# A change to a kernel

A Trainium2 kernel in Tile. Each change is traced through the code before it is run; then its result is given, and at the end why.

## The inputs

From the reference program:

~~~python
kernel_name = 'mk_prb_d2_jaxref_r4_7aa8d6'
~~~

The reference program's inputs, by name, type and shape:

~~~text
L0_attn_x: float32 [2, 2048, 256]
L0_attn_w_qkv: float32 [256, 768]
L0_attn_w_out: float32 [256, 256]
L0_ffn_w1: float32 [1024, 256]
L0_ffn_b1: float32 [1024]
L0_ffn_w2: float32 [256, 1024]
L0_ffn_b2: float32 [256]
L1_attn_time_mix_k: float32 [256]
L1_attn_time_mix_v: float32 [256]
L1_attn_time_mix_r: float32 [256]
L1_attn_W_k: float32 [256, 256]
L1_attn_W_v: float32 [256, 256]
L1_attn_W_r: float32 [256, 256]
L1_attn_W_o: float32 [256, 256]
L1_attn_time_decay: float32 [256]
L1_attn_time_first: float32 [256]
L1_ffn_router: float32 [256, 8]
L1_ffn_experts_gate: float32 [8, 256, 128]
L1_ffn_experts_up: float32 [8, 256, 128]
L1_ffn_experts_down: float32 [8, 128, 256]
L1_ffn_shared_gate: float32 [256, 256]
L1_ffn_shared_up: float32 [256, 256]
L1_ffn_shared_down: float32 [256, 256]
~~~

## The kernel

This version passes the check below. Parts that the changes do not touch are left out, as marked.

~~~python
from collections import deque
from contextlib import ExitStack, nullcontext
import numpy as np
import concourse.bass as bass
import concourse.tile as tile
from concourse import bass_isa, mybir
from concourse._compat import with_exitstack
from concourse.masks import make_identity
F32 = mybir.dt.float32
F32R = mybir.dt.float32r
F16 = mybir.dt.float16
I32 = mybir.dt.int32
U32 = mybir.dt.uint32
AF = mybir.ActivationFunctionType
ALU = mybir.AluOpType
AX = mybir.AxisListType
PSUM = bass.MemoryType.PSUM
DRAM = bass.MemoryType.DRAM
B, T, C = 2, 2048, 256
NH, HD = 16, 16
HID = 1024
NE = 8
ED = 128
P = 128
CH = 512
NT = CH // P
NCHUNK = B * T // CH
CT = 256
N2 = CT // P
CPB = T // CH
VW = NH * 17 + 15
EPS = 1e-5
NEG = -3.0e38
BOUND = 31.0
LAG = 2
PACE = 800.0
MINSTEP = 60
YB = 2
MANUAL = "p"
UNIT = 900.0
DUE = 8000.0
EW = 20000.0
HOLD = 3500.0
LX = 1.0
AE = 8
AB = 4
OTE = "v"
HP = 1000
HM = 0
PVB = 1
PMB = 3
GROUPS = [(0, 4), (4, 7)]
BLOCKS = [(c, 0, NT) for c in range(NCHUNK - 1)] + [(NCHUNK - 1, 0, N2), (NCHUNK - 1, N2, N2)]
PEQ = mybir.EngineType.PE
SPQ = mybir.EngineType.SP
INPUTS = [
    "L0_attn_x", "L0_attn_w_qkv", "L0_attn_w_out", "L0_ffn_w1", "L0_ffn_b1", "L0_ffn_w2", "L0_ffn_b2",
    "L1_attn_time_mix_k", "L1_attn_time_mix_v", "L1_attn_time_mix_r", "L1_attn_W_k", "L1_attn_W_v",
    "L1_attn_W_r", "L1_attn_W_o", "L1_attn_time_decay", "L1_attn_time_first", "L1_ffn_router",
    "L1_ffn_experts_gate", "L1_ffn_experts_up", "L1_ffn_experts_down", "L1_ffn_shared_gate",
    "L1_ffn_shared_up", "L1_ffn_shared_down",
]
class Layer:
    def __init__(self, tc, io, out, ctx):
        self.tc, self.nc, self.io, self.out, self.ctx = tc, tc.nc, io, out, ctx
        self.V, self.S, self.G, self.PE = tc.nc.vector, tc.nc.scalar, tc.nc.gpsimd, tc.nc.tensor
        pool = lambda n, b, **k: ctx.enter_context(tc.tile_pool(name=n, bufs=b, **k))
        self.cp = pool("const", 1)
        self.sm = pool("small", 2)
        self.psS = pool("psS", 2, space=PSUM)
        self.psPV = pool("psPV", PVB, space=PSUM)
        self.psM = pool("psM", PMB, space=PSUM)
        self.dr = pool("dr", 1, space=DRAM)
        self.slots, self.clock = [0.0] * PMB, 0.0
    def mtile(self, name, dt=F32):
        n = CH if dt == F32 else 2 * CH
        self.slots[self.slots.index(min(self.slots))] = self.clock + HOLD
        return self.psM.tile([P, n], dt, tag="m", name=name)
    def const(self, name, shape, dt=F32):
        return self.cp.tile(shape, dt, tag=name, name=name)
    def setup(self):
        V, G, c, dr = self.V, self.G, self.const, self.dr
        self.id32 = c("id32", [P, P])
        make_identity(self.nc, self.id32)
        self.mhalf = c("mhalf", [P, NT])
        G.memset(self.mhalf, -0.5)
        self.iota = c("iota", [P, NE])
        G.iota(self.iota, pattern=[[1, NE]], base=0, channel_multiplier=0, allow_small_or_imprecise_dtypes=True)
        self.iot = c("iot", [P, 40])
        G.iota(self.iot, pattern=[[1, 40]], base=0, channel_multiplier=0, allow_small_or_imprecise_dtypes=True)
        self.sc = c("sc", [P, 40])
        self.nsc = 0
# ... lines 93 to 95 left out
        self.xd = [dr.tile([CH, 2 * C], F16, name=f"xd{k}") for k in range(NCHUNK)]
        self.rd = [dr.tile([CH, C], F32, name=f"rd{k}") for k in range(NCHUNK)]
        self.xnd = [dr.tile([CH, 2 * C], F16, name=f"xnd{k}") for k in range(NCHUNK)]
        self.x1d = [dr.tile([CH, C], F32, name=f"x1d{k}") for k in range(NCHUNK)]
        self.x2d = [dr.tile([CH, C], F32, name=f"x2d{k}") for k in range(NCHUNK)]
        self.cap = [CH * (b - a) for a, b in GROUPS]
        self.ntl = [-(-((2 * n + NE * (P - 1)) // P) // 2) * 2 for n in self.cap]
        self.xsd = [dr.tile([NE * (n + P), 2 * C], F16, name=f"xsd{k}") for k, n in enumerate(self.cap)]
        self.yd = [dr.tile([n * P, C], F32, name=f"yd{k}") for k, n in enumerate(self.ntl)]
    def col(self):
        self.nsc += 1
        return self.sc[:, self.nsc - 1 : self.nsc]
    def amax(self, i, src):
        V = self.V
        t = self.sm.tile([P, 1], F32, tag="am1", name="am1")
        V.tensor_reduce(t, src, AX.XY if len(src.shape) == 3 else AX.X, ALU.max, apply_absolute_value=True)
        V.tensor_tensor(self.am[:, i : i + 1], self.am[:, i : i + 1], t, ALU.max)
    def allmax(self, a, b):
        self.G.partition_all_reduce(self.amr[:, a:b], self.am[:, a:b], P, bass_isa.ReduceOp.absmax)
    def pow2(self, src):
        V = self.V
        e, r = self.col(), self.col()
        V.tensor_scalar(e, src, 1e-30, None, ALU.max)
        V.tensor_single_scalar(e.bitcast(I32), e.bitcast(I32), 0x7F800000, ALU.bitwise_and)
        V.reciprocal(r, e)
        return e, r
    def mulc(self, k, *xs):
        o = self.col()
        if len(xs) == 1:
            self.V.tensor_scalar(o, xs[0], k, None, ALU.mult)
        else:
            self.V.tensor_scalar(o, xs[0], xs[1], k, ALU.mult, ALU.mult)
            for x in xs[2:]:
                self.V.tensor_tensor(o, o, x, ALU.mult)
        return o
    def split(self, hi, lo, src, s, eng=None):
        if eng is self.S:
            self.S.activation(hi, src, AF.Copy, scale=s)
        elif eng is self.G:
            self.G.tensor_scalar(hi, src, s, 1.0, ALU.mult, ALU.mult)
        else:
            self.V.tensor_scalar(hi, src, s, None, ALU.mult)
        self.V.scalar_tensor_tensor(lo, src, s, hi, ALU.mult, ALU.subtract)
    def weights_a(self, st, p0):
        nc, V, S, G, PE, io, c = self.nc, self.V, self.S, self.G, self.PE, self.io, self.const
        w1 = st.tile([P, 8, C], F32, name="w1")
        nc.sync.dma_start(w1, io["L0_ffn_w1"].rearrange("(u p) d -> p u d", p=P))
        w2 = st.tile([P, 2, HID], F32, name="w2")
# ... lines 144 to 146 left out
        self.b2 = p0.tile([P, C], F32, name="b2")
        nc.sync.dma_start(self.b2, io["L0_ffn_b2"].partition_broadcast(P))
        wq = st.tile([P, 2, 3 * C], F32, name="wq")
        nc.sync.dma_start(wq, io["L0_attn_w_qkv"].rearrange("(u p) d -> p u d", p=P))
        id16 = st.tile([P, P], F16, name="id16")
        V.tensor_copy(id16, self.id32)
        s1 = st.tile([P, 8, C], F16, name="s1")
        S.activation(s1, w1, AF.Sign)
        s2 = st.tile([P, 2, HID], F16, name="s2")
        S.activation(s2, w2, AF.Sign)
        self.s1T = p0.tile([P, 2, HID], F16, name="s1T")
        self.s2T = p0.tile([P, 8, C], F16, name="s2T")
# ... lines 159 to 163 left out
        self.al1 = c("al1", [P, 8])
        V.tensor_reduce(self.al1, w1, AX.X, ALU.add, apply_absolute_value=True)
        V.tensor_scalar(self.al1, self.al1, 1.0 / C, None, ALU.mult)
        al2 = c("al2", [P, 2])
        V.tensor_reduce(al2, w2, AX.X, ALU.add, apply_absolute_value=True)
        self.amax(0, self.al1)
        self.amax(1, self.b1)
# ... lines 171 to 183 left out
        al2d = self.dr.tile([2, P], F32, name="al2d")
        nc.sync.dma_start(al2d.rearrange("u p -> p u"), al2)
        self.al2b = p0.tile([P, C], F32, name="al2b")
        nc.sync.dma_start(self.al2b, al2d.rearrange("u p -> (u p)").partition_broadcast(P))
        self.e0, self.r0 = self.pow2(self.amr[:, 2:3])
# ... lines 189 to 194 left out
    def weights_b(self, st):
        nc, V, S, G, PE, io, c = self.nc, self.V, self.S, self.G, self.PE, self.io, self.const
        wo = st.tile([P, 2, C], F32, name="wo")
# ... lines 198 to 200 left out
        self.fst = c("fst", [P, 2])
        for i, n in enumerate("kvr"):
            nc.sync.dma_start(self.tm[:, i, :], io[f"L1_attn_time_mix_{n}"].rearrange("(u p) -> p u", p=P))
        nc.sync.dma_start(self.dec, io["L1_attn_time_decay"].rearrange("(u p) -> p u", p=P))
        nc.sync.dma_start(self.fst, io["L1_attn_time_first"].rearrange("(u p) -> p u", p=P))
        W = {}
        for n in "kvro":
            W[n] = st.tile([P, 2, C], F32, name=f"W{n}")
# ... lines 209 to 211 left out
        gu = st.tile([P, NE + 2, 2, 2 * ED], F32, name="gu")
# ... lines 213 to 219 left out
        dn = st.tile([P, NE + 2, C], F32, name="dn")
# ... lines 221 to 225 left out
        om = self.sm.tile([P, 6], F32, tag="om", name="om")
# ... lines 227 to 280 left out
    def layernorm(self, x, xn, name):
        V, G, wk = self.V, self.G, self.sm
        n = x.shape[1]
        st = wk.tile([P, n, 6], F32, tag="lnst", name=f"st{name}")
        mv = wk.tile([P, n, 2], F32, tag="lnmv", name=f"mv{name}")
        rs = wk.tile([P, n], F32, tag="lnrs", name=f"rs{name}")
# ... lines 287 to 293 left out
    def halves(self, xhl, xn):
        self.S.copy(xhl[:, :, 0:C], xn)
        self.V.tensor_tensor(xhl[:, :, C:], xn, xhl[:, :, 0:C], ALU.subtract)
    def mm3(self, out, lh, ll, rh, rl, start, stop, **k):
        n = len(lh)
        seq = [(lh[i], rh[i]) for i in range(n)] + [(ll[i], rh[i]) for i in range(n)] + [(lh[i], rl[i]) for i in range(n)]
        for i, (a, b) in enumerate(seq):
            self.PE.matmul(out, a, b, start=start and i == 0, stop=stop and i == len(seq) - 1, **k)
    def prepare(self, c, xp):
        nc, V, G = self.nc, self.V, self.G
        x = xp.tile([P, NT, C], F32, tag="x", name=f"x{c}", bufs=3)
        nc.sync.dma_start(x, self.io["L0_attn_x"].flatten_outer_dims()[c * CH : (c + 1) * CH].rearrange("(t p) d -> p t d", p=P))
        xn = xp.tile([P, NT, C], F32, tag="xn", name=f"xn{c}", bufs=1)
        self.layernorm(x, xn, f"a{c}")
        xhl = xp.tile([P, NT, 2 * C], F16, tag="xhl", name=f"xhl{c}")
        self.halves(xhl, xn)
        xT = xp.tile([P, 4, CH], F16, tag="xT", name=f"xT{c}")
        for t in range(NT):
            nc.sync.dma_start_transpose(xT[:, :, t * P : (t + 1) * P], xhl[:, t])
        nc.sync.dma_start(self.xd[c].rearrange("(t p) d -> p t d", p=P), xhl)
        for t in range(NT):
            G.tensor_tensor(x[:, t], x[:, t], self.b2, ALU.add)
        self.s0[c] = (x, xT, xp.tile([P, 8, 2, CH], F16, tag="h", name=f"h{c}"))
    def ffn_in(self, c, u, xp):
        S, PE = self.S, self.PE
        _, xT, h = self.s0[c]
        if u % 2 == 0:
            self.psh = self.psS.tile([P, 2, CH], F32, tag="s", name=f"psh{c}_{u}")
        ps = self.psh[:, u % 2]
        for k in range(4):
            PE.matmul(ps, self.s1T[:, k % 2, u * P : (u + 1) * P], xT[:, k], start=k == 0, stop=k == 3)
        hf = xp.tile([P, CH], F32, tag="hf", name=f"hf{c}_{u}", bufs=3)
        S.activation(hf, ps, AF.Gelu, bias=self.b1[:, u : u + 1], scale=self.al1[:, u : u + 1])
        self.split(h[:, u, 0], h[:, u, 1], hf, self.sh, self.G)
    def ffn_out(self, c, t, xp):
        V, G, PE = self.V, self.G, self.PE
        x, _, h = self.s0[c]
        ps = self.mtile(f"psr{c}_{t}")[:, 0:C]
        for u in range(8):
            for hl in range(2):
                PE.matmul(ps, h[:, u, hl, t * P : (t + 1) * P], self.s2T[:, u], start=u == 0 and hl == 0, stop=u == 7 and hl == 1)
        r = xp.tile([P, C], F32, tag="r", name=f"r{c}_{t}")
        V.tensor_tensor(r, ps, self.al2b, ALU.mult)
        G.tensor_tensor(r, r, x[:, t], ALU.add)
        self.nc.sync.dma_start(self.rd[c][t * P : (t + 1) * P], r)
    def stageA(self, c):
        nc, V, S, G, PE, wk = self.nc, self.V, self.S, self.G, self.PE, self.wk
        i = c % CPB
        ex = self.exact
        SD = F32 if ex else F16
        npk = 1 if ex else 2
        kTs, vs = [], []
        qT = [wk.tile([P, npk, CH], SD, tag="qT", name=f"qT{c}_{g}", bufs=7) for g in range(4)]
        xTs = {}
        def load(t):
            xTs[t] = wk.tile([P, 4, P], F16, tag="xTa", name=f"xTa{c}_{t}", bufs=2)
            nc.sync.dma_start_transpose(xTs[t], self.xd[c][t * P : (t + 1) * P])
        load(0)
        yield 0, 0
        for t in range(NT):
            nm = f"{c}_{t}"
            if t + 1 < NT:
                load(t + 1)
            xT = xTs[t]
            kT = self.kv.tile([P, 4 * npk, P], SD, tag="kT", name=f"kT{nm}")
            v = self.kv.tile([P, VW], F32, tag="v", name=f"v{nm}")
# ... lines 360 to 364 left out
            w = lambda hl, a, b: [self.wq[:, hl, cc, a:b] for cc in range(2)]
            pv = self.mtile(f"psv{nm}")
            self.mm3(pv[:, 0:C], lh, ll, w(0, 2 * C, 3 * C), w(1, 2 * C, 3 * C), True, True)
            S.activation(vh[:, :, 0:16], pv[:, 0:C].rearrange("p (h e) -> p h e", e=16), AF.Copy, scale=self.wqu)
            yield 650, 0
            ps = self.mtile(f"psqk{nm}")
            self.mm3(ps, lh, ll, w(0, 0, 2 * C), w(1, 0, 2 * C), True, True)
            ra = wk.tile([P, CH], F32, tag="ra", name=f"ra{nm}", bufs=1)
            rb = wk.tile([P, CH], F32, tag="rb", name=f"rb{nm}", bufs=1)
            pos = i * NT + t
            tab = lambda k: self.cs[:, k, pos, :].rearrange("p (e t) -> p e t", t=2).unsqueeze(1).to_broadcast([P, 2 * NH, 8, 2])
            r4 = lambda x: x.rearrange("p (h e t) -> p h e t", e=8, t=2)
# ... lines 377 to 383 left out
            if ex:
                self.exact_rows(c, t, rq, rk, qT, kT, kTs)
            else:
                S.activation(rb, rot, AF.Square)
                n2 = self.sm.tile([P, 2 * NH], F32, tag="n2", name=f"n2{nm}")
                V.tensor_reduce(n2, rb.rearrange("p (h e) -> p h e", e=16), AX.X, ALU.add)
                kr = self.sm.tile([P, NH], F32, tag="kr", name=f"kr{nm}")
                G.partition_all_reduce(kr, n2[:, NH:], P, bass_isa.ReduceOp.max)
                qs, ks = self.qk[:, 0], self.qk[:, 1]
                dup = lambda x: x.unsqueeze(2).to_broadcast([P, NH, 2, 16])
                V.tensor_copy(ks[:, :, 0:64].rearrange("p h (r e) -> p h r e", r=2)[:, :, :, 0:16], dup(rk))
                V.tensor_tensor(ks[:, :, 16:32], rk, ks[:, :, 0:16], ALU.subtract)
                flat = lambda x: x.rearrange("p h e -> p (h e)")
                nc.sync.dma_start_transpose(kT, flat(ks))
                yield 0, 0
                V.tensor_scalar(qs[:, :, 0:32].rearrange("p h (r e) -> p h r e", r=2), dup(rq), 0.25, None, ALU.mult)
                V.scalar_tensor_tensor(qs[:, :, 32:48], rq, 0.25, qs[:, :, 0:16], ALU.mult, ALU.subtract)
                if pos > 0:
                    V.tensor_tensor(kr, kr, self.krun, ALU.max)
                self.krun = kr
                bd = self.sm.tile([P, NH], F32, tag="bd", name=f"bd{nm}")
                V.tensor_tensor(bd, n2[:, 0:NH], kr, ALU.add)
                V.tensor_tensor(self.bmax, self.bmax, bd, ALU.max)
                V.tensor_scalar(qs[:, :, 48:49], bd.unsqueeze(2), -0.125, None, ALU.mult)
                for g in range(4):
                    nc.sync.dma_start_transpose(qT[g][:, :, t * P : (t + 1) * P], flat(qs)[:, g * 256 : (g + 1) * 256])
            yield 0, 0
            kTs.append(kT)
            vs.append(v)
        self.kTs[c], self.vs[c], self.qTs[c] = kTs, vs, qT
    def exact_rows(self, c, t, rq, rk, qT, kT, kTs):
        V, S, PE, wk = self.V, self.S, self.PE, self.wk
        nm = f"{c}_{t}"
        st = self.qk.bitcast(F32)
        qs, ks = st[:, 0], st[:, 1]
        V.tensor_scalar(qs[:, :, 0:16], rq, 0.25, None, ALU.mult)
        V.memset(qs[:, :, 16:17], 0.0)
        V.tensor_copy(ks[:, :, 0:16], rk)
        def turn(src, dsts, w):
            ps = self.mtile(f"psx{nm}_{w}")
            for g in range(4):
                PE.transpose(ps[:, g * P : (g + 1) * P], src[:, 4 * g : 4 * g + 4, :].rearrange("p a b -> p (a b)"), self.id32)
            for g, dst in enumerate(dsts):
                V.tensor_copy(dst, ps[:, g * P : (g + 1) * P])
        q = [x[:, 0, t * P : (t + 1) * P] for x in qT]
        turn(qs, q, 0)
        turn(ks, [kT[:, g] for g in range(4)], 1)
        tiles = [x for cc in range(c - c % CPB, c) for x in self.kTs[cc]] + kTs + [kT]
        m = self.sm.tile([P, NH, CPB + 1], F32, tag="xm", name=f"xm{nm}")
        V.memset(m, NEG)
        for h in range(NH):
            g, r = h // 4, slice(32 * (h % 4), 32 * (h % 4) + 32)
            past = tiles[:-1]
            for n in range(0, len(past), 4):
                ps = self.mtile(f"psm{nm}_{h}_{n}")
                k = min(4, len(past) - n)
                for j in range(k):
                    PE.matmul(ps[:, j * P : (j + 1) * P], q[g][r], past[n + j][r, g, :], start=True, stop=True)
                V.tensor_reduce(m[:, h, n // 4 : n // 4 + 1], ps[:, 0 : k * P], AX.X, ALU.max)
            ps = self.mtile(f"psd{nm}_{h}")
            PE.matmul(ps[:, 0:P], q[g][r], kT[r, g, :], start=True, stop=True)
            ra = wk.tile([P, P], F32, tag="rb", name=f"xd{nm}_{h}", bufs=1)
            V.tensor_copy(ra, ps[:, 0:P])
            self.G.affine_select(ra, ra, pattern=[[-1, P]], compare_op=ALU.is_ge, fill=NEG, base=0, channel_multiplier=1)
            V.tensor_reduce(m[:, h, CPB : CPB + 1], ra, AX.X, ALU.max)
        V.tensor_reduce(qs[:, :, 16:17], m, AX.X, ALU.max)
        V.tensor_scalar(qs[:, :, 16:17], qs[:, :, 16:17], -1.0, None, ALU.mult)
        turn(qs, q, 2)
    def slot(self, b, nh):
        return b if nh == 2 else b % 2 * 2 + b // 2
    def scores(self, blk, g, j, a):
        V, S, G, PE, wk = self.V, self.S, self.G, self.PE, self.wk
        c, t0, nq = blk
        c0, f0 = c - c % CPB, (c % CPB) * NT + t0
        kT = self.kTs[c0 + j // NT][j % NT]
        q0, qw, nh = max(0, j - f0) * P, nq * P, 2 * NT // nq
        s = self.psS.tile([P, nh, qw], F32, tag="s", name=f"s{c}_{t0}_{g}_{j}_{a}")
        for b in range(nh):
            h = nh * a + b
            r, n, m = (slice(32 * h, 32 * h + 32), g, 0) if self.exact else (slice(64 * (h % 2), 64 * (h % 2) + 64), 2 * g + h // 2, h // 2)
            diag = j >= f0 and not self.exact
            PE.matmul(s[:, self.slot(b, nh), q0:], kT[r, n, :], self.qTs[c][g][r, m, t0 * P + q0 : t0 * P + qw], start=True, stop=True)
            if diag:
                PE.matmul(s[:, self.slot(b, nh), q0 : q0 + P], self.eye, self.future, start=False, stop=True, skip_group_check=True)
        p = wk.tile([P, nh, qw], F32, tag="p", name=f"p{c}_{t0}_{g}_{j}_{a}", bufs=3)
        S.activation(p[:, :, q0:], s[:, :, q0:], AF.Exp)
        if self.exact and j >= f0:
            pd = p[:, :, q0 : q0 + P]
            G.affine_select(pd, pd, pattern=[[0, nh], [1, P]], compare_op=ALU.is_ge, fill=0.0, base=0, channel_multiplier=-1)
        return p
    def weigh(self, blk, g, j, a, p):
        V, PE, wk = self.V, self.PE, self.wk
        c, t0, nq = blk
        c0, f0 = c - c % CPB, (c % CPB) * NT + t0
        nk, q0, qw, nh = f0 + nq, max(0, j - f0) * P, nq * P, 2 * NT // nq
        v = self.vs[c0 + j // NT][j % NT]
        if j == 0 and a == 0:
            self.pv = self.psPV.tile([P, CH], F32, tag="pv", name=f"pv{c}_{t0}_{g}")
            if g == 0:
                self.o = wk.tile([P, nq, C], F32, tag="o", name=f"o{c}_{t0}", bufs=1)
        pv, o = self.pv, self.o
        for b in range(nh):
            k = nh * a + b
            h, r = 4 * g + k, 32 * k
            PE.matmul(pv[r : r + 32, q0:qw], v[:, 17 * h : 17 * h + 32], p[:, self.slot(b, nh), q0:], start=j == 0, stop=j == nk - 1, skip_group_check=True)
    def finish(self, blk, g, pv, o):
        V, PE, wk = self.V, self.PE, self.wk
        c, t0, nq = blk
        qw = nq * P
        oT = wk.tile([P, CH], F32, tag="oT", name=f"oT{c}_{t0}_{g}", bufs=1)
        V.tensor_copy(oT[:, 0:qw], pv[:, 0:qw])
        yield 0, 2000
        ps = self.mtile(f"pso{c}_{t0}_{g}")
        for t in range(nq):
            PE.transpose(ps[:, t * P : (t + 1) * P], oT[:, t * P : (t + 1) * P], self.id32)
        p4 = ps[:, 0:qw].rearrange("p (t h e) -> p t h e", t=nq, e=32)
        rc = self.sm.tile([P, nq, 4], F32, tag="rc", name=f"rc{c}_{t0}_{g}")
        V.tensor_scalar(rc, p4[:, :, :, 16], 1e-30, None, ALU.max)
        V.reciprocal(rc, rc)
        for t in range(nq):
            V.tensor_tensor(
                o[:, t, 64 * g : 64 * g + 64].rearrange("p (h e) -> p h e", e=16), p4[:, t, :, 0:16],
                rc[:, t].unsqueeze(2).to_broadcast([P, 4, 16]), ALU.mult,
            )
        self.closed.add((blk, g))
        yield 430, 0
    def stageC(self, blk, o):
        nc, V, S, PE, wk = self.nc, self.V, self.S, self.PE, self.wk
        c, t0, nq = blk
        keep = blk == BLOCKS[-1]
        if keep:
            xT = self.pre[c, t0 // N2] = wk.tile([P, 4, CT], F16, tag="xT2", name=f"xT2{c}_{t0}", bufs=2)
        while (blk, 3) not in self.closed:
            yield 0, 200
        yield 0, 3000
        f = lambda hl: [oT[:, hl, cc * P : (cc + 1) * P] for cc in range(2)]
        w = lambda hl: [self.wo[:, hl, cc] for cc in range(2)]
        for t in range(nq + 1):
            if t > 0:
                oT, r = late
            if t < nq:
                r1 = wk.tile([P, C], F32, tag="r0", name=f"r0{c}_{t0}_{t}", bufs=2)
                nc.sync.dma_start(r1, self.rd[c][(t0 + t) * P : (t0 + t + 1) * P])
                oT1 = wk.tile([P, 2, 2 * P], F16, tag="oTs", name=f"oTs{c}_{t0}_{t}", bufs=2)
# ... lines 528 to 530 left out
                self.split(oT1[:, 0], oT1[:, 1], ps[:, 0:C], self.so, S)
                late = oT1, r1
                yield 250, (3000 if t == 0 else 0)
            if t > 0:
                ps = self.mtile(f"psx1{c}_{t0}_{t - 1}")[:, 0:C]
                self.mm3(ps, f(0), f(1), w(0), w(1), True, True)
                rows = slice((t0 + t - 1) * P, (t0 + t) * P)
                V.scalar_tensor_tensor(r, ps, self.ou, r, ALU.mult, ALU.add)
                nc.sync.dma_start(self.x1d[c][rows], r)
                xn = wk.tile([P, 1, C], F32, tag="xnc", name=f"xnc{c}_{t0}_{t}", bufs=1)
                self.layernorm(r.unsqueeze(1), xn, f"b{c}_{t0}_{t}")
                xhl = wk.tile([P, 1, 2 * C], F16, tag="xhc", name=f"xhc{c}_{t0}_{t}", bufs=1)
                self.halves(xhl, xn)
                if keep:
                    nc.sync.dma_start_transpose(xT[:, :, (t - 1) * P : t * P], xhl[:, 0])
                else:
                    nc.sync.dma_start(self.xnd[c][rows], xhl[:, 0])
                self.ready[c] = t0 + t
                yield 650, 1500
    def stageD(self, c, hf):
        nc, V, S, G, PE, wk = self.nc, self.V, self.S, self.G, self.PE, self.wk
        first = c % CPB == 0 and hf == 0
        nm = f"{c}_{hf}"
        grp = next((k for k, (a, b) in enumerate(GROUPS) if a <= c < b), None)
        n0 = 0 if grp is None else (c - GROUPS[grp][0]) * NT + hf * N2
        t2 = lambda tag, shape=(P, 2, CT), dt=F32, bufs=1: wk.tile(list(shape), dt, tag=tag, name=f"{tag}{nm}", bufs=bufs)
        small = lambda n, sh, dt=F32: self.sm.tile(sh, dt, tag=n, name=f"{n}{nm}")
        rows = slice(hf * CT, (hf + 1) * CT)
        while self.ready.get(c, 0) < (hf + 1) * N2:
            yield 0, 200
# ... lines 561 to 566 left out
        xT = self.pre.pop((c, hf))
        yield 0, self.due - self.clock
        x1 = t2("x1", (P, N2, C))
        nc.sync.dma_start(x1, self.x1d[c][rows].rearrange("(t p) d -> p t d", p=P))
# ... lines 571 to 579 left out
        def mix(m):
            n = "kvr"[m]
            ms = wk.tile([P, 2, 2, CT], F16, tag="ms", name=f"ms{nm}{n}", bufs=2)
            mf = wk.tile([P, 2, CT], F32, tag="so", name=f"mf{nm}{n}", bufs=1)
            for cc in range(2):
                V.scalar_tensor_tensor(mf[:, cc], df[:, cc], self.tm[:, m, cc : cc + 1], prev[:, cc], ALU.mult, ALU.add)
            self.split(ms[:, 0], ms[:, 1], mf, self.ssm, G)
            return ms
        ms = [mix(0), mix(1)]
        yield 0, 500
        pg = [self.mtile(f"psg{nm}_{k}") for k in range(2)]
        for k in range(2):
            for u in range(2):
                us = slice(u * P, (u + 1) * P)
                self.mm3(
                    pg[k][:, u * CT : (u + 1) * CT], [self.gu[:, NE + k, 0, cc, us] for cc in range(2)],
                    [self.gu[:, NE + k, 1, cc, us] for cc in range(2)], [xT[:, cc] for cc in range(2)], [xT[:, 2 + cc] for cc in range(2)], True, True,
                )
            yield 1300, 0
        th = t2("d2")
        S.activation(f(th), pg[0], AF.Tanh, scale=self.gts)
# ... lines 601 to 609 left out
        mx, pb, sm = small("rmx", [P, N2]), small("rpb", [P, N2, NE]), small("rsm", [P, N2])
        V.tensor_reduce(mx, lg, AX.X, ALU.max)
        bc = lambda x, n=NE: x.unsqueeze(2).to_broadcast([P, N2, n])
        V.tensor_tensor(pb, lg, bc(mx), ALU.subtract)
# ... lines 614 to 619 left out
        for t in range(N2):
            V.max(m8[:, t], pb[:, t])
            V.max_index(i8[:, t], m8[:, t], pb[:, t])
        tl = slice(n0, n0 + N2)
        ei, cf = self.ei[:, tl], self.cf[:, tl]
        V.tensor_copy(ei, i8[:, :, 0:2])
# ... lines 626 to 633 left out
        yield 0, 3000
        for m, (n, dst) in enumerate((("k", kS), ("v", vS), ("r", eR))):
            ps = self.mtile(f"ps{n}{nm}")
            w = self.wT[n]
            for eh in range(2):
                es = slice(eh * P, (eh + 1) * P)
                self.mm3(
                    ps[:, eh * CT : (eh + 1) * CT], [w[:, 0, cc, es] for cc in range(2)], [w[:, 1, cc, es] for cc in range(2)],
                    [ms[m][:, 0, cc] for cc in range(2)], [ms[m][:, 1, cc] for cc in range(2)], True, True,
                )
            if n == "r":
                V.tensor_scalar(f(eR), ps, self.nku, 88.0, ALU.mult, ALU.min)
                S.activation(eR, eR, AF.Exp)
            else:
                S.activation(f(dst), ps, AF.Copy, scale=self.ku)
            if m == 0:
                ms.append(mix(2))
            yield 1300, (2000 if m == 1 else 0)
        if grp is not None:
            xhl = t2("xhl2", (P, N2, 2 * C), F16)
            nc.sync.dma_start(xhl, self.xnd[c][rows].rearrange("(t p) d -> p t d", p=P))
# ... lines 655 to 671 left out
        S.activation(sn, sn, AF.Exp, scale=-1.0)
# ... lines 673 to 679 left out
        S.activation(d1, d1, AF.Exp, scale=-1.0)
# ... lines 681 to 725 left out
    def preload(self, c, hf):
        if (c, hf) in self.pre or self.ready.get(c, 0) < (hf + 1) * N2:
            return
        xT = self.pre[c, hf] = self.wk.tile([P, 4, CT], F16, tag="xT2", name=f"xT2{c}_{hf}", bufs=2)
        for t in range(N2):
            self.nc.sync.dma_start_transpose(xT[:, :, t * P : (t + 1) * P], self.xnd[c][(hf * N2 + t) * P : (hf * N2 + t + 1) * P])
        self.due = self.clock + DUE
    def expert_in(self, nm, xs, ids, coef=None):
        V, S, wk = self.V, self.S, self.wk
# ... lines 735 to 739 left out
        th = wk.tile([P, 2, P], F32, tag="eth", name=f"eth{nm}", bufs=3)
# ... lines 741 to 748 left out
    def expert(self, w, i):
        if isinstance(i, int):
            return w[:, i]
        x = w[:, bass.ds(i, 1)]
        return x.rearrange("p e a b c -> p (e a) b c") if len(x.shape) == 5 else x.rearrange("p e a b -> p (e a) b")
    def expert_turn(self, nm, th):
        ps = self.mtile(f"pth{nm}")
        for t in range(2):
            self.PE.transpose(ps[:, t * P : (t + 1) * P], th[:, t], self.id32)
        hT = self.wk.tile([P, 2, 2 * P], F16, tag="ehT", name=f"ehT{nm}", bufs=3)
        self.split(hT[:, 0], hT[:, 1], ps[:, 0 : 2 * P], 2.0**-26, self.S)
        return hT
    def expert_out(self, nm, hT, ids):
        ps = self.mtile(f"psy{nm}")
        for t in range(2):
            tok = slice(t * P, (t + 1) * P)
            w = lambda hl: [self.expert(self.dn, ids[t])[:, hl]]
            self.mm3(ps[:, t * C : (t + 1) * C], [hT[:, 0, tok]], [hT[:, 1, tok]], w(0), w(1), True, True)
        return ps
    def dispatch(self, grp, nm, n0, oa, o4, xhl):
        V, G, PE = self.V, self.G, self.PE
        cap, SR = self.cap[grp], self.cap[grp] + P
        tl = slice(n0, n0 + N2)
        ei, rk = self.ei[:, tl], self.rk[:, tl]
        small = lambda n, sh, dt=F32: self.sm.tile(sh, dt, tag=n, name=f"{n}{nm}")
        ps = self.mtile(f"psrk{nm}")
        for m, mat in enumerate((self.below, self.ones)):
            PE.matmul(ps[:, m * N2 * NE : (m + 1) * N2 * NE], mat, oa.rearrange("p t e -> p (t e)"), start=True, stop=True)
        rr = small("rrr", [P, N2, NE])
        for t in range(N2):
# ... lines 779 to 789 left out
    def stageE(self, grp):
        nc, V, S, G, PE, wk = self.nc, self.V, self.S, self.G, self.PE, self.wk
        cap, SR, ntl = self.cap[grp], self.cap[grp] + P, self.ntl[grp]
        nt = cap // P
        one = lambda n, sh, dt=F32: self.cp.tile(sh, dt, tag=n, name=f"{n}{grp}{self.exact}")
# ... lines 795 to 804 left out
        ge, lt = (wk.tile([P, 40, NE], F32, tag="ys", name=f"{k}{grp}", bufs=2)[:, 0:ntl] for k in ("ege", "elt"))
        V.tensor_tensor(lt, it, b8(ic), ALU.is_lt)
        V.tensor_tensor(ge, it, b8(ex), ALU.is_ge)
        V.tensor_tensor(ge, ge, lt, ALU.mult)
        yield 0, 0
        ff, fi = one("eff", [P, 40]), one("efi", [P, 40], I32)
        of, oi = one("eof", [P, 40]), one("eoi", [P, 40], I32)
# ... lines 812 to 823 left out
        _, at = nc.values_load_multi_w_load_instructions(ti[0:1, 0:NE], engines=[SPQ], min_val=0, max_val=NE * SR - P)
# ... lines 825 to 838 left out
        def load(i):
            if i % 8 == 0:
                n = min(8, ntl - i)
                _, self.off = nc.values_load_multi_w_load_instructions(oi[0:1, i : i + n], engines=[SPQ], min_val=0, max_val=NE * SR - P)
            xs[i] = wk.tile([P, 4, P], F16, tag="xe", name=f"xe{grp}_{i}", bufs=4)
            nc.sync.dma_start_transpose(xs[i], self.xsd[grp][bass.ds(self.off[i % 8], P), :])
# ... lines 845 to 848 left out
        for i in range(0, ntl + 4, 2):
# ... lines 850 to 864 left out
            if 0 <= j < ntl:
                ps = self.expert_out(f"{grp}_{j}", hT.pop(j), ids.pop(j))
                ys = wk.tile([P, 2, C], F32, tag="ys", name=f"ys{grp}_{j}", bufs=2)
# ... lines 868 to 870 left out
        for n in range(nt):
            c, r = GROUPS[grp][0] + n // NT, (n % NT) * P
            x2 = wk.tile([P, C], F32, tag="x2", name=f"x2{grp}_{n}", bufs=2)
            nc.sync.dma_start(x2, self.x2d[c][r : r + P])
            ys = []
            for k in range(2):
                y = wk.tile([P, C], F32, tag=f"yg{k}", name=f"yg{k}{grp}_{n}", bufs=YB)
                G.indirect_dma_start(y, None, self.yd[grp], bass.IndirectOffsetOnAxis(ap=pi[:, 2 * n + k : 2 * n + k + 1], axis=0))
                ys.append(y)
            yield 0, 0
            for k in range(2):
# ... lines 882 to 884 left out
    def run(self):
        tc, nc, V, G = self.tc, self.nc, self.V, self.G
        self.setup()
        self.s0 = {}
        with tc.tile_pool(name="p0", bufs=1) as p0, tc.tile_pool(name="xp", bufs=2) as xp:
            with tc.tile_pool(name="wsta", bufs=1) as st:
                self.weights_a(st, p0)
                self.prepare(0, xp)
            with tc.tile_pool(name="wstb", bufs=1) as st:
                wb = self.weights_b(st)
                self.prepare(1, xp)
                z = st.tile([P, 2 * C], F16, name="z")
                V.memset(z, 0.0)
                self.zero = self.dr.tile([P, 2 * C], F16, name="zero")
                nc.sync.dma_start(self.zero, z)
                for c in range(NCHUNK):
                    for u in range(8):
                        self.ffn_in(c, u, xp)
                        if c > 0 and u % 2:
                            self.ffn_out(c - 1, u // 2, xp)
                        if u == 4 and c + 2 < NCHUNK:
                            self.prepare(c + 2, xp)
                        next(wb, None)
                for t in range(NT):
                    self.ffn_out(NCHUNK - 1, t, xp)
                for _ in wb:
                    pass
        c = self.const
        self.carry = c("carry", [P, 3, 2])
        self.cnt = c("cnt", [P, NE])
        self.ones1 = c("ones1", [P, 1])
        V.memset(self.ones1, 1.0)
        self.ones = c("ones", [P, P], F16)
        V.memset(self.ones, 1.0)
        self.below = c("below", [P, P], F16)
        G.affine_select(self.below, self.ones, pattern=[[1, P]], compare_op=ALU.is_ge, fill=0.0, base=-1, channel_multiplier=-1)
        self.eye = c("eye", [P, P], F16)
        V.tensor_copy(self.eye, self.id32)
        self.future = c("future", [P, P], F16)
        V.memset(self.future, 0.0)
        G.affine_select(self.future, self.future, pattern=[[1, P]], compare_op=ALU.is_ge, fill=-60000.0, base=0, channel_multiplier=-1)
        nt = max(self.cap) // P
        self.ei, self.cf, self.rk = c("ei", [P, nt, 2]), c("cf", [P, nt, 2]), c("rk", [P, nt, 2])
        self.bmax = c("bmax", [P, NH])
        V.memset(self.bmax, 0.0)
        self.qk = c("qk", [P, 2, NH, 64], F16)
        G.memset(self.qk, 0.0)
        G.memset(self.qk[:, 1, :, 48:49], 1.0)
        self.wk = self.ctx.enter_context(tc.tile_pool(name="work", bufs=1))
        self.kv = self.ctx.enter_context(tc.tile_pool(name="kv", bufs=T // P))
        with self.ordered():
            self.body(False)
        bm = self.sm.tile([P, NH], F32, name="bm")
        G.partition_all_reduce(bm, self.bmax, P, bass_isa.ReduceOp.max)
        flag = self.sm.tile([P, 1], F32, name="flag")
        V.tensor_reduce(flag, bm, AX.X, ALU.max)
        V.tensor_single_scalar(flag, flag, 8 * BOUND, ALU.is_le)
        fi = self.sm.tile([P, 1], I32, name="fi")
        V.tensor_copy(fi, flag)
        tight = nc.values_load(fi[0:1, 0:1], min_val=0, max_val=1)
        with tc.If(tight < 1):
            st = self.qk.bitcast(F32)
            V.memset(st, 0.0)
            V.memset(st[:, 1, :, 16:17], 1.0)
            self.body(True)
    def ordered(self):
        e = mybir.EngineType
        names = {"p": e.PE, "a": e.Activation, "v": e.DVE, "g": e.Pool, "s": e.SP}
        return self.tc.manual_schedule(engines={names[x] for x in MANUAL}) if MANUAL else nullcontext()
    def body(self, exact):
        self.exact = exact
        self.kTs, self.vs, self.qTs = {}, {}, {}
        self.clock, self.slots = 0.0, [0.0] * PMB
        for _ in self.stageA(0):
            pass
        ends, first, rest, side, nxt = deque(), deque(), deque(), deque(), deque()
        add = lambda q, g: q.append([g, 0.0])
        def step(q, now=False):
            if not q or not now and (q[0][1] > self.clock or min(self.slots) > self.clock):
                return None
            r = next(q[0][0], None)
            if r is None:
                q.popleft()
                return 0.0
            cost, wait = r
            if cost < 0:
                side.append(q.popleft())
                return 0.0
            self.clock += cost
            q[0][1] = self.clock + wait * LX
            return cost
        def fill():
            self.turn += 1
            for q in (ends, first, (rest, side)[self.turn % 2], (side, rest)[self.turn % 2]):
                r = step(q)
                if r is not None:
                    return r
            return None
        def drain():
            while ends or first or rest or side:
                if fill() is None:
                    self.clock += 200.0
        def weigh(blk, g, j, a, p):
            self.weigh(blk, g, j, a, p)
            c, t0, nq = blk
            if j < (c % CPB) * NT + t0 + nq - 1 or (a + 1) * 2 < nq:
                return
            while ends:
                step(ends, True)
            while g == 0 and first:
                if step(first, True) == 0.0:
                    self.clock += 200.0
            add(ends, self.finish(blk, g, self.pv, self.o))
            step(ends, True)
            if g == 3:
                add(first, self.stageC(blk, self.o))
                for h in range(t0 // N2, (t0 + nq) // N2):
                    add(rest, self.stageD(c, h))
                for k, (_, b) in enumerate(GROUPS):
                    if b == c + 1:
                        add(rest, self.stageE(k))
        self.turn, self.pre, self.ready, self.closed, self.due = 0, {}, {}, set(), 0.0
        late, credit = [], 0.0
        for blk in [(c, 0, NT) for c in range(NCHUNK)] if exact else BLOCKS:
            c, t0, nq = blk
            nk = (c % CPB) * NT + t0 + nq
            units = [(g, j, a) for g in range(4) for j in range(nk) for a in range(nq // 2)]
            begin = len(units) - 2 * nk + AB if (c + 1) % CPB == 0 else len(units) // 4 + LAG + 1
            steps, done = 4 * NT + 1, 0
            if c + 1 < NCHUNK and t0 + nq == NT:
                add(nxt, self.stageA(c + 1))
            for n, (g, j, a) in enumerate(units):
                late.append((blk, g, j, a, self.scores(blk, g, j, a)))
                if len(late) > LAG:
                    weigh(*late.pop(0))
                q0 = max(0, j - (nk - nq)) * P
                self.clock += UNIT * (nq * P - q0) / (nq * P)
                credit = min(credit + PACE, 6000.0)
                if nxt and n >= begin and not exact:
                    want = (n - begin + 1) * steps / max(1, len(units) - begin - AE)
                    while nxt and done < want:
                        r = step(nxt)
                        if r is None:
                            break
                        credit -= max(r, MINSTEP)
                        done += 1
                if exact:
                    drain()
                while credit > 0:
                    r = fill()
                    if r is None:
                        break
                    credit -= max(r, MINSTEP)
            while nxt:
                if step(nxt) is None:
                    self.clock += 200.0
        while late:
            weigh(*late.pop(0))
        drain()
@with_exitstack
def emit(ctx: ExitStack, tc: tile.TileContext, io, out):
    Layer(tc, io, out, ctx).run()
def rope_tables():
    inv = (np.float32(1.0) / np.float32(10000.0) ** (np.arange(0, HD, 2, dtype=np.float32) / np.float32(HD))).astype(np.float32)
    f = np.outer(np.arange(T, dtype=np.float32), inv).astype(np.float32)
    cos, sin = np.cos(f), np.sin(f)
    t = np.zeros((2, T, HD), np.float32)
    t[0, :, 0::2] = cos
    t[0, :, 1::2] = cos
    t[1, :, 0::2] = -sin
    t[1, :, 1::2] = sin
    return t
def kernel(**inputs):
    import concourse.bacc as bacc
    from concourse.bass_utils import run_bass_kernel_spmd
    nc = bacc.Bacc("TRN2", target_bir_lowering=False, num_devices=1)
    arrays = {n: np.ascontiguousarray(inputs[n]) for n in INPUTS}
    arrays["tables"] = rope_tables()
    io = {n: nc.dram_tensor(f"in_{n}", a.shape, mybir.dt.from_np(a.dtype), kind="ExternalInput").ap() for n, a in arrays.items()}
    out = nc.dram_tensor("out", (B, T, C), F32, kind="ExternalOutput").ap()
    with tile.TileContext(nc, schedule_with_timeline_sim=True) as tc:
        emit(tc, io, out)
    r = run_bass_kernel_spmd(nc, [{f"in_{n}": a for n, a in arrays.items()}], core_ids=[0])
    return r.results[0]["out"]
~~~

## The check

Each version is built for the chip and then run in the instruction-level simulator with its race detector on. The run must end, and the outputs must be finite and agree with the reference within bounds. A version can fail by a data race, a semaphore race, a deadlock, NaN or inf, wrong values, a read of memory that it has not written, or a refusal by the build. The simulator fills memory that was never written with NaN and refuses most reads of bytes that still belong to an earlier tile. Tile gives a tile its slot at its first write; tiles of one tag take their slots in the order in which the code first writes them, while other ready work may be reordered; a deadlock over slots is found when the kernel is built. The race detector takes semaphore waits and drains, with what follows from them, as order. Queue order serves between TensorE's matmuls and transposes, except in the row-tile case below; on another engine it does not order a compute instruction's write after an earlier compute instruction's read, whatever the distance. It also counts as data races, when nothing orders them, two engines on one PSUM bank and 32-partition quadrant, reads included; two matmuls from different row tiles of one tiling mode into one bank and quadrant; and two Pool instructions in which different Q7 cores both read or both write the same 16 partitions, the cores being counted from each operand's start partition. A wait on an engine's compute instruction covers its earlier compute instructions. Most reads of SBUF or PSUM bytes last written under another tensor's name are refused, padding included.

## Change 1, to the kernel above

~~~diff
--- before.py
+++ after.py
@@ -451,41 +451,49 @@
         turn(qs, q, 2)
     def slot(self, b, nh):
         return b if nh == 2 else b % 2 * 2 + b // 2
-    def scores(self, blk, g, j, a):
-        V, S, G, PE, wk = self.V, self.S, self.G, self.PE, self.wk
+    def units(self, blk, exact):
         c, t0, nq = blk
-        c0, f0 = c - c % CPB, (c % CPB) * NT + t0
+        f0 = (c % CPB) * NT + t0
+        if exact:
+            return [(g, h, 2, 0, nq, j) for g in range(4) for j in range(f0 + nq) for h in (0, 2)]
+        return [(g, 0, 4, a, N2, j) for g in range(4) for a in range(0, nq, N2) for j in range(f0 + a + N2)]
+    def scores(self, blk, unit):
+        S, G, PE, wk = self.S, self.G, self.PE, self.wk
+        c, t0, nq = blk
+        g, h0, nh, a, na, j = unit
+        nm = f"{c}_{t0 + a}_{g}_{j}_{h0}"
+        c0, f0 = c - c % CPB, (c % CPB) * NT + t0 + a
         kT = self.kTs[c0 + j // NT][j % NT]
-        q0, qw, nh = max(0, j - f0) * P, nq * P, 2 * NT // nq
-        s = self.psS.tile([P, nh, qw], F32, tag="s", name=f"s{c}_{t0}_{g}_{j}_{a}")
+        q0, qw = max(0, j - f0) * P, na * P
+        qs = slice((t0 + a) * P + q0, (t0 + a) * P + qw)
+        s = self.psS.tile([P, nh, qw], F32, tag="s", name=f"s{nm}")
         for b in range(nh):
-            h = nh * a + b
+            h = h0 + b
             r, n, m = (slice(32 * h, 32 * h + 32), g, 0) if self.exact else (slice(64 * (h % 2), 64 * (h % 2) + 64), 2 * g + h // 2, h // 2)
-            diag = j >= f0 and not self.exact
-            PE.matmul(s[:, self.slot(b, nh), q0:], kT[r, n, :], self.qTs[c][g][r, m, t0 * P + q0 : t0 * P + qw], start=True, stop=True)
-            if diag:
-                PE.matmul(s[:, self.slot(b, nh), q0 : q0 + P], self.eye, self.future, start=False, stop=True, skip_group_check=True)
-        p = wk.tile([P, nh, qw], F32, tag="p", name=f"p{c}_{t0}_{g}_{j}_{a}", bufs=3)
+            PE.matmul(s[:, self.slot(b, nh), q0:], kT[r, n, :], self.qTs[c][g][r, m, qs], start=True, stop=True)
+        if j >= f0 and not self.exact:
+            for b in range(2):
+                PE.matmul(s[:, 2 * b : 2 * b + 2, q0 : q0 + P], self.eye, self.future, start=False, stop=True, skip_group_check=True)
+        p = wk.tile([P, nh, qw], F32, tag="p", name=f"p{nm}", bufs=3)
         S.activation(p[:, :, q0:], s[:, :, q0:], AF.Exp)
         if self.exact and j >= f0:
             pd = p[:, :, q0 : q0 + P]
             G.affine_select(pd, pd, pattern=[[0, nh], [1, P]], compare_op=ALU.is_ge, fill=0.0, base=0, channel_multiplier=-1)
         return p
-    def weigh(self, blk, g, j, a, p):
-        V, PE, wk = self.V, self.PE, self.wk
+    def weigh(self, blk, unit, p):
+        PE, wk = self.PE, self.wk
         c, t0, nq = blk
-        c0, f0 = c - c % CPB, (c % CPB) * NT + t0
-        nk, q0, qw, nh = f0 + nq, max(0, j - f0) * P, nq * P, 2 * NT // nq
+        g, h0, nh, a, na, j = unit
+        c0, f0 = c - c % CPB, (c % CPB) * NT + t0 + a
+        q0 = max(0, j - f0) * P
         v = self.vs[c0 + j // NT][j % NT]
-        if j == 0 and a == 0:
+        if j == 0 and a == 0 and h0 == 0:
             self.pv = self.psPV.tile([P, CH], F32, tag="pv", name=f"pv{c}_{t0}_{g}")
             if g == 0:
                 self.o = wk.tile([P, nq, C], F32, tag="o", name=f"o{c}_{t0}", bufs=1)
-        pv, o = self.pv, self.o
         for b in range(nh):
-            k = nh * a + b
-            h, r = 4 * g + k, 32 * k
-            PE.matmul(pv[r : r + 32, q0:qw], v[:, 17 * h : 17 * h + 32], p[:, self.slot(b, nh), q0:], start=j == 0, stop=j == nk - 1, skip_group_check=True)
+            h, r = 4 * g + h0 + b, 32 * (h0 + b)
+            PE.matmul(self.pv[r : r + 32, a * P + q0 : (a + na) * P], v[:, 17 * h : 17 * h + 32], p[:, self.slot(b, nh), q0:], start=j == 0, stop=j == f0 + na - 1, skip_group_check=True)
     def finish(self, blk, g, pv, o):
         V, PE, wk = self.V, self.PE, self.wk
         c, t0, nq = blk
@@ -920,9 +928,9 @@
         G.affine_select(self.below, self.ones, pattern=[[1, P]], compare_op=ALU.is_ge, fill=0.0, base=-1, channel_multiplier=-1)
         self.eye = c("eye", [P, P], F16)
         V.tensor_copy(self.eye, self.id32)
-        self.future = c("future", [P, P], F16)
+        self.future = c("future", [P, 2, P], F16)
         V.memset(self.future, 0.0)
-        G.affine_select(self.future, self.future, pattern=[[1, P]], compare_op=ALU.is_ge, fill=-60000.0, base=0, channel_multiplier=-1)
+        G.affine_select(self.future, self.future, pattern=[[0, 2], [1, P]], compare_op=ALU.is_ge, fill=-60000.0, base=0, channel_multiplier=-1)
         nt = max(self.cap) // P
         self.ei, self.cf, self.rk = c("ei", [P, nt, 2]), c("cf", [P, nt, 2]), c("rk", [P, nt, 2])
         self.bmax = c("bmax", [P, NH])
@@ -984,10 +992,11 @@
             while ends or first or rest or side:
                 if fill() is None:
                     self.clock += 200.0
-        def weigh(blk, g, j, a, p):
-            self.weigh(blk, g, j, a, p)
+        def weigh(blk, unit, p):
+            self.weigh(blk, unit, p)
             c, t0, nq = blk
-            if j < (c % CPB) * NT + t0 + nq - 1 or (a + 1) * 2 < nq:
+            g, h0, nh, a, na, j = unit
+            if h0 + nh < 4 or a + na < nq or j < (c % CPB) * NT + t0 + nq - 1:
                 return
             while ends:
                 step(ends, True)
@@ -1007,18 +1016,17 @@
         late, credit = [], 0.0
         for blk in [(c, 0, NT) for c in range(NCHUNK)] if exact else BLOCKS:
             c, t0, nq = blk
-            nk = (c % CPB) * NT + t0 + nq
-            units = [(g, j, a) for g in range(4) for j in range(nk) for a in range(nq // 2)]
+            units = self.units(blk, exact)
+            nk = len(units) // 8
             begin = len(units) - 2 * nk + AB if (c + 1) % CPB == 0 else len(units) // 4 + LAG + 1
             steps, done = 4 * NT + 1, 0
             if c + 1 < NCHUNK and t0 + nq == NT:
                 add(nxt, self.stageA(c + 1))
-            for n, (g, j, a) in enumerate(units):
-                late.append((blk, g, j, a, self.scores(blk, g, j, a)))
+            for n, unit in enumerate(units):
+                late.append((blk, unit, self.scores(blk, unit)))
                 if len(late) > LAG:
                     weigh(*late.pop(0))
-                q0 = max(0, j - (nk - nq)) * P
-                self.clock += UNIT * (nq * P - q0) / (nq * P)
+                self.clock += UNIT
                 credit = min(credit + PACE, 6000.0)
                 if nxt and n >= begin and not exact:
                     want = (n - begin + 1) * steps / max(1, len(units) - begin - AE)
~~~

### Trace

1. The hunks, in diff order.
 - `units`: a new list of (g, h0, nh, a, na, j). It replaces the (g, j, a) order.
 - `scores`: the non-exact path uses nh=4, qw=256, so `s` is [128,4,256] F32 in psS tag "s". The mask becomes two 256-column matmuls after all score matmuls. `p` keeps 4 KiB per partition.
 - `weigh`: pv columns become `a*P+q0:(a+na)*P`, with start at j==0 for each a.
 - `future`: grows to [P,2,P] F16 with pattern [[0,2],[1,P]].
 - The inner `weigh` has a new completion test.
 - The loop: `nk = len(units) // 8`, clock `+= UNIT`, and `begin` keeps its formula.

2. `future` and operands. Memset writes all 256 columns under the name `future`, and affine_select ignores the middle index, so both copies hold the mask. The growth is 256 bytes per partition. The mask matmul moves 256 F16 columns into `s[:, 2*b:2*b+2, q0:q0+P]`: slots 2b and 2b+1 span 512 floats, one 2 KiB bank. `eye` is 128x128 F16. The operands are legal.

3. Banks of the score matmuls. `slot` gives b=0,1,2,3 -> 0,2,1,3. Even heads use rows 0-63 and fill slots 0,1 (bank 0); odd heads use rows 64-127 and fill slots 2,3 (bank 1). Do two row tiles share a bank? No: `b % 2 * 2` separates them. In the exact path nh=2 and qw=512, so each head has its own bank.

4. Written bits on a diagonal unit, say j=f0, q0=0. b=0 has `start=True`: bank 0's bits clear, then slot 0's are set. b=2 also has `start=True` in bank 0. The Trainium skill's PSUM page says the first matmul's flag clears the bits of the whole 2 KiB bank over the written quadrants, data left alone. So slot 0's bits are now clear and slot 1's are set. The mask matmul with `start=False` then covers columns `q0:q0+P` of slots 0 and 1: there it adds on slot 1 and overwrites slot 0. Columns `q0:q0+P` of slot 0 end up holding 0 or -60000, with the scores and the bound shift gone there. Slot 2 suffers the same through b=3. The old code issued each mask straight after its own score matmul, while the bits were still set. Heads 0 and 1 of every group therefore get exp(0)=1 on each visible diagonal key: finite wrong values, certain if the kernel runs.

5. pv. For a nq=4 block, a=0 covers columns 0:256 for all its j, then a=2 covers 256:512. The start at a=2, j=0 clears bits of the quadrant's bank, but a=0's sums are already complete and the data stay. Heads use separate quadrants. Completion: the last unit of each g has a+na=4, h0+nh=4, j=f0+3, so `finish` is added once per g. For exact, the last unit has h0=2, na=4 and the last j. This closes.

6. Pacing and slot lifetimes. kv has `bufs=T // P` = 16, exactly one batch of tags kT and v. Chunk 4's first v therefore needs the slot of chunk 0's v (j=0), and so on. The only boundary is c=3 to c=4, where `begin` takes the `2 * nk` arm. Is the old tile finished by then?
 Before: 128 units, j outer and a inner, g=3 from n=96, nk=16, begin=128-32+4=100. The j=0 units are 96 and 97, weighed by n=99. Closed there.
 After: f0=12, so each g has 14 units (a=0) plus 16 (a=2) = 30, 120 in all, nk=15, begin=120-30+4=94. Group 3 starts at n=90; its a=0 pass is 90..103 and its a=2 pass is 104..119. Unit 104 reads j=0 again and is weighed at n=106 because of LAG=2. So chunk 0's v for j=0, 1, 2 is last read at n=106, 107, 108, long after begin.

7. Steps of `stageA(4)`. want=(n-93)*17/(120-94-8)=0.944(n-93). Completed steps: n=94 -> 1, n=95 -> 2, n=99 -> 6, n=103 -> 10, n=104 -> 11. Step 1 is load(0). `steps = 4 * NT + 1` implies four yields per t, three of them printed; one must lie in the omitted lines. With it after the rope, psv0 is issued in step 2 (n=95), psv1 in step 6 (n=99), psv2 in step 10 (n=103) and psqk2 in step 11 (n=104). With it before psv, psv2 comes at step 11 (n=104) and psqk2 at step 12 (n=105).

8. Does an early PE step merely wait? `pv = self.mtile(...)` takes one of PMB=3 psM slots and is read by `S.activation(vh..., pv...)`. The definition of `vh` is left out, but it is the only printed writer shaped as the values, and `v` is what `vs` keeps, so `vh` is taken as a view of `v`. That write needs the old v slot, whose release needs the weigh matmul of unit 104, 105 or 106. So psv0, psv1 and psv2 all stay occupied: three slots, all of psM.
 The next mtile is psqk2, issued at n=104 or 105. `MANUAL = "p"` puts PE in `manual_schedule`, so its order is the code's. weigh(104) is issued at n=106, after psqk2.
 The cycle: psqk2 waits for a psM slot, the slot waits for the activation into v, that waits for the release of chunk 0's v, and that waits for weigh(104), which stands behind psqk2 on PE.

9. Could throttling delay these steps past n=106? `step` refuses when `min(self.slots) > self.clock`. Each mtile reserves 3500 and the clock gains at least 900 per unit. stageA takes two mtiles per four steps, about 3600 plus the 650 yields, so it does not fill three reservations alone. The other queues hold stageC(2) and stageD(2), added near the start of c=3; with a credit of 800 per unit over 94 units they should be spent, and nxt is tried before `fill` anyway. The g=2 finish uses one mtile around n=94. A long throttle is unlikely, though omitted stage lines prevent an exact count.

10. kT has the same early reuse: its transposing DMA waits for scores(104). That delays the t=1 write of `ks`, which shares `self.qk`. It adds to the blockage but is not needed for it. Other boundaries (c to c+1 inside a batch) have free kv slots, so they close.

11. Ranking. The slot cycle of step 8 is met when the kernel is built, ahead of any value. The overwritten diagonal scores of step 4 are certain should the build get through. The forecast is a deadlock over psM and kv slots, with wrong values as the second possibility.

Verdict before the run: it deadlocks (chance of passing: 2 in 100).

### Result

The version deadlocked.

~~~text
DeadlockException: Deadlock detected!
Tile v4_0_7677 (needed by I-7678, InstMemset from kernel.py::361) is waiting for a slot of tag 'v' of pool 'kv' (bufs=16); all of that tag's slots are held by v0_0_1965, v0_1_2009, v0_2_2054, v0_3_2097, v1_0_2267, v1_1_2350, v1_2_2408, v1_3_2490, v2_0_3043, v2_1_3263, v2_2_3524, v2_3_3696, v3_0_4737, v3_1_5013, v3_2_5449, v3_3_5668.
Tile x20_2_13930 (needed by I-13931, InstDMACopy from kernel.py::882) is waiting for a slot of tag 'x2' of pool 'work' (bufs=2); all of that tag's slots are held by x20_0_13881, x20_1_13906.
Tile r03_0_2_8277 (needed by I-8278, InstDMACopy from kernel.py::534) is waiting for a slot of tag 'r0' of pool 'work' (bufs=2); all of that tag's slots are held by r03_0_0_8239, r03_0_1_8247.
Tile psqk4_2_7880 (needed by I-7881, InstMatmult from kernel.py::301) is waiting for a slot of tag 'm' of pool 'psM' (bufs=3); all of that tag's slots are held by psv4_0_7680, psv4_1_7768, psv4_2_7861.
Tile xTa5_0_8391 (needed by I-8392, InstDmaTransposeAnt from kernel.py::350) is waiting for a slot of tag 'xTa' of pool 'work' (bufs=2); all of that tag's slots are held by xTa4_2_7762, xTa4_3_7855.
Tile kT4_1_7764 (needed by I-7817, InstDmaTransposeAnt from kernel.py::397) is waiting for a slot of tag 'kT' of pool 'kv' (bufs=16); all of that tag's slots are held by kT0_1_2008, kT0_2_2053, kT0_3_2096, kT1_0_2266, kT1_1_2349, kT1_2_2407, kT1_3_2489, kT2_0_3042, kT2_1_3262, kT2_2_3523, kT2_3_3695, kT3_0_4736, kT3_1_5012, kT3_2_5448, kT3_3_5667, kT4_0_7676.
If the tiles on a line above must be live at the same time, raise bufs= for their tag or give some of them another tag.
  line 1073, in kernel: with tile.TileContext(nc, schedule_with_timeline_sim=True) as tc:
~~~

## Trying a fix

Steps 6 to 8 found this deadlock: v4_0 waits in kv, psv4_0 to psv4_2 fill psM, psqk4_2 blocks PE ahead of weigh(104). The repair must move begin beyond the last j=0 read. Step 4's bit clearing is mended too, by one start per bank.

~~~diff
--- before.py
+++ after.py
@@ -471,5 +471,5 @@
             h = h0 + b
             r, n, m = (slice(32 * h, 32 * h + 32), g, 0) if self.exact else (slice(64 * (h % 2), 64 * (h % 2) + 64), 2 * g + h // 2, h // 2)
-            PE.matmul(s[:, self.slot(b, nh), q0:], kT[r, n, :], self.qTs[c][g][r, m, qs], start=True, stop=True)
+            PE.matmul(s[:, self.slot(b, nh), q0:], kT[r, n, :], self.qTs[c][g][r, m, qs], start=b < 2, stop=True, skip_group_check=True)
         if j >= f0 and not self.exact:
             for b in range(2):
@@ -1018,6 +1018,6 @@
             c, t0, nq = blk
             units = self.units(blk, exact)
-            nk = len(units) // 8
-            begin = len(units) - 2 * nk + AB if (c + 1) % CPB == 0 else len(units) // 4 + LAG + 1
+            nk = (c % CPB) * NT + t0 + nq
+            begin = len(units) - nk + AB if (c + 1) % CPB == 0 else len(units) // 4 + LAG + 1
             steps, done = 4 * NT + 1, 0
             if c + 1 < NCHUNK and t0 + nq == NT:
~~~

For c=3, begin becomes 120-16+4=108. The v reads for j=0 to 3 are weighed by n=109, while t=3 starts no earlier than n=111. Heads 2 and 3 overwrite cleared columns and set their bits, so both masks add. Space is unchanged. The stages' 17 steps now crowd four units, and another slot cycle hidden by the first, or by left-out lines, is the main risk. Chance of passing: 83 in 100.

The patched version passed the check.

The pass confirms that the later `begin` and one start per bank suffice together; neither edit ran alone, and nothing ran on a chip. The patch cures both faults and keeps the new order. `stageA(4)` loses overlap with chunk 3; more `kv` slots would be another place to mend if SBUF has room, which was not tried, so the try's "must move begin" is too strict. The try's n=111 rests, like step 7, on a fourth yield per t that lies in left-out lines. "now crowd four units" is too firm: the pacing asks for that, but `min(self.slots) > self.clock` can spread the steps.

## Why change 1 failed

By the stated slot rule, a recycled slot is free only after its old tile's last use. Where that use stands on a manually ordered engine, no instruction that waits for the slot, directly or through other tiles, may precede it there. Before the change, group 3's `j=0` units were 96 and 97, weighed by n=99, ahead of `begin` = 100.

The second rule is the written bits' rule from the Trainium skill's PSUM page. While columns of a bank still await an accumulation, a matmul with `start=True` elsewhere in that bank and quadrant loses them their bits. In the patched version heads 2 and 3 of the non-exact path use `start=False`: their columns' bits are clear, so they overwrite and set them, and the mask then adds in both slots.

On a chip. The build stops while the instructions are being ordered, so no program exists and nothing reaches a chip.

The trace in hindsight. Step 8 decided it, on step 7's count. It inferred from left-out lines that `vh` is a view of `v`; the message adds that the first write of `v4_0` is an InstMemset. Step 7 left n=104 or 105 open: `kT4_0` has its slot while `kT0_1` keeps one, which points to n=104. Step 9's guess held: no throttle prevented the cycle.

Step 4's fault never produced values, since the build stopped first. The patched version mends it in the same run, so no run showed it alone.

To carry over. When a loop's order changes in a kernel with a manually ordered engine, recompute the last read of each recycled slot and compare it with where the next producer is issued. Then count whether that producer's blocked tiles can fill a pool that the same engine needs first.
